# A change to a kernel

A Trainium2 kernel in Tile. Each change is traced through the code before it is run; then its result is given, and at the end why.

## The inputs

From the reference program:

~~~python
kernel_name = 'mk_recurrent_d1_jaxref_r8_1856e0'
~~~

The reference program's inputs, by name, type and shape:

~~~text
L0_attn_x: float32 [2, 1024, 512]
L0_attn_w_qkv: float32 [1536, 512]
L0_attn_b_qkv: float32 [1536]
L0_attn_w_out: float32 [512, 512]
L0_attn_b_out: float32 [512]
L0_ffn_w_gate: float32 [8, 170, 64]
L0_ffn_w_up: float32 [8, 170, 64]
L0_ffn_w_down: float32 [8, 64, 170]
~~~

## The kernel

This version passes the check below. Parts that the changes do not touch are left out, as marked.

~~~python
from contextlib import ExitStack
import numpy as np
import concourse.bass as bass
import concourse.tile as tile
from concourse import mybir
from concourse.masks import make_identity
from concourse._compat import with_exitstack
F32 = mybir.dt.float32
F32R = mybir.dt.float32r
BF16 = mybir.dt.bfloat16
AF = mybir.ActivationFunctionType
ALU = mybir.AluOpType
AX = mybir.AxisListType
PSUM = bass.MemoryType.PSUM
DRAM = bass.MemoryType.DRAM
P = 128
B, S, D = 2, 1024, 512
NT = B * S
H, HD = 32, 16
NG = H // 4
KD = D // P
C8, H8 = D // 8, 170
# ... lines 23 to 25 left out
BIG = 1e30
ROW_M, ROW_A = 16, 17
NR = 68
_TRIPLES = [(1, 2, 3), (1, 4, 5), (1, 7, 6), (2, 4, 6), (2, 5, 7), (3, 4, 7), (3, 6, 5)]
def octonion_terms():
# ... lines 31 to 40 left out
    for (j, i, k), sign in s.items():
        assert (i, k) not in terms
        terms[i, k] = (j, sign)
    assert len(terms) == 64
# ... lines 45 to 65 left out
):
    nc = tc.nc
    const = ctx.enter_context(tc.tile_pool(name="const", bufs=1))
    ident = const.tile([P, P], F32, name="ident")
    make_identity(nc, ident)
    eps = const.tile([P, 1], F32, name="eps")
    nc.gpsimd.memset(eps, EPS)
    xnT = const.tile([P, KD, NT], F32, name="xnT")
    dram = ctx.enter_context(tc.tile_pool(name="dram", bufs=1, space=DRAM))
    gate = dram.tile([NT // P, P, D], F32, name="gate")
    with ExitStack() as ff:
        wpool = ff.enter_context(tc.tile_pool(name="ffw", bufs=1))
        mg = wpool.tile([P, KD, HID], F32R, name="mg")
        mu = wpool.tile([P, KD, HID], F32R, name="mu")
        md = wpool.tile([P, NM, D], F32R, name="md")
        ones = wpool.tile([64, P], F32, name="ones")
        nc.gpsimd.memset(ones, 1.0)
        scale = {n: wpool.tile([P, 3], F32, name=f"sc_{n}") for n in "gud"}
        copies = [0]
        def signed_copy(dst, src, sign):
# ... lines 86 to 89 left out
            elif n == 3:
# ... lines 91 to 93 left out
        with tc.tile_pool(name="prep", bufs=2) as prep, tc.tile_pool(
            name="xin", bufs=6
        ) as xin, tc.tile_pool(name="nat", bufs=1) as natp, tc.tile_pool(
            name="ps_tr", bufs=3, space=PSUM
        ) as ps_tr, tc.tile_pool(name="ps_sum", bufs=2, space=PSUM) as ps_sum:
            def load_weight(src, name):
                w = prep.tile([P, HID], F32, tag="w", name=f"w_{name}", bufs=3)
# ... lines 101 to 103 left out
            def ternary(w, name):
                part = prep.tile([64, 1], F32, tag="part", name=f"part_{name}")
                nc.vector.tensor_reduce(
                    part, w[0:64, :], AX.X, ALU.add, apply_absolute_value=True
                )
                tot = ps_sum.tile([P, 1], F32, tag="tot", name=f"tot_{name}")
                nc.tensor.matmul(tot, lhsT=ones, rhs=part, start=True, stop=True)
                sc = scale[name]
# ... lines 112 to 117 left out
                nc.vector.scalar_tensor_tensor(w, w, sc[:, 1:2], q, ALU.is_gt, ALU.subtract)
            def expand_in(w, m):
                for kt in range(KD):
                    for k in range(8):
                        for r in range(2):
                            j, sign = TERMS[2 * kt + r, k]
                            signed_copy(
                                m[r * 64 : (r + 1) * 64, kt, k * H8 : (k + 1) * H8],
# ... lines 126 to 128 left out
            def expand_down(w):
# ... lines 130 to 139 left out
                for mt in range(NM):
                    fs = min(P, HID - mt * P)
                    pt = ps_tr.tile([P, 512], F32, tag="tr", name=f"ptd_{mt}")
                    for kp in range(4):
                        nc.tensor.transpose(
                            pt[:fs, kp * P : (kp + 1) * P],
                            nat[:, kp, mt * P : mt * P + fs],
                            ident,
                        )
                    nc.scalar.copy(md[:fs, mt, :], pt[:fs, :])
            def layer_norm(t):
                xt = xin.tile([P, D], F32, tag="xt", name=f"xt_{t}")
                nc.sync.dma_start(out=xt, in_=x[t * P : (t + 1) * P, :])
                st = prep.tile([P, 6], F32, tag="st", name=f"st_{t}")
                nc.vector.bn_stats(st, xt)
# ... lines 155 to 159 left out
                nc.vector.reciprocal(rs, sd)
                xn = xin.tile([P, D], F32, tag="xn", name=f"xn_{t}", bufs=3)
                nc.vector.tensor_scalar(xn, xt, mv[:, 0:1], rs, ALU.subtract, ALU.mult)
                pt = ps_tr.tile([P, KD, P], F32, tag="tr", name=f"ptx_{t}")
                for c in range(KD):
                    nc.tensor.transpose(pt[:, c, :], xn[:, c * P : (c + 1) * P], ident)
                nc.scalar.copy(xnT[:, :, t * P : (t + 1) * P], pt)
            al_dram = dram.tile([2, H, S], F32, name="al_dram")
            al = natp.tile([H, S], F32, tag="al", name="al")
            nc.scalar.dma_start(out=al, in_=calibi)
            al2 = natp.tile([H, 2, S], F32R, tag="al2", name="al2")
            nc.vector.tensor_copy(al2[:, 0, :], al)
            nc.vector.tensor_tensor(al2[:, 1, :], al, al2[:, 0, :].bitcast(F32), ALU.subtract)
            for n in range(2):
                nc.sync.dma_start(out=al_dram[n], in_=al2[:, n, :].bitcast(F32))
# ... lines 175 to 187 left out
        with tc.tile_pool(name="xs", bufs=2) as xs, tc.tile_pool(
            name="hid", bufs=3
        ) as hid, tc.tile_pool(name="ps_g", bufs=2, space=PSUM) as ps_g, tc.tile_pool(
            name="ps_u", bufs=2, space=PSUM
        ) as ps_u, tc.tile_pool(name="ps_d", bufs=1, space=PSUM) as ps_d:
            NB = NT // 512
            halves, downs = {}, {}
            def split(tb):
                src = xnT[:, :, tb * 512 : (tb + 1) * 512]
                xh = xs.tile([P, KD, 512], F32R, tag="xh", name=f"xh_{tb}")
                xl = xs.tile([P, KD, 512], F32R, tag="xl", name=f"xl_{tb}")
                nc.gpsimd.tensor_copy(xh, src)
                nc.vector.tensor_tensor(xl, src, xh, ALU.subtract)
                halves[tb] = (xh, xl)
            def gate_up(tb, mt):
                fs = min(P, HID - mt * P)
                rows = slice(mt * P, mt * P + fs)
                pg = ps_g.tile([P, 512], F32, tag="pg", name=f"pg_{tb}_{mt}")
                pu = ps_u.tile([P, 512], F32, tag="pu", name=f"pu_{tb}_{mt}")
                for ps, m in ((pg, mg), (pu, mu)):
                    for kt in range(KD):
                        for n, part in enumerate(halves[tb]):
                            nc.tensor.matmul(
                                ps[:fs, :],
                                lhsT=m[:, kt, rows],
                                rhs=part[:, kt, :],
                                start=(kt == 0 and n == 0),
                                stop=(kt == KD - 1 and n == 1),
                            )
                sg = hid.tile([P, 512], F32, tag="sg", name=f"sg_{tb}_{mt}")
                nc.scalar.activation(sg[:fs, :], pg[:fs, :], AF.Silu, scale=scale["g"][:fs, 0:1])
                h = hid.tile([P, 512], F32, tag="h", name=f"h_{tb}_{mt}")
                nc.vector.scalar_tensor_tensor(
                    h[:fs, :], pu[:fs, :], scale["u"][:fs, 0:1], sg[:fs, :], ALU.mult, ALU.mult
                )
                hh = hid.tile([P, 512], F32R, tag="hh", name=f"hh_{tb}_{mt}")
                hl = hid.tile([P, 512], F32R, tag="hl", name=f"hl_{tb}_{mt}")
                nc.scalar.copy(hh[:fs, :], h[:fs, :])
                nc.gpsimd.tensor_tensor(hl[:fs, :], h[:fs, :], hh[:fs, :], ALU.subtract)
                downs[tb, mt] = (hh, hl)
            def down(tb, mt):
                fs = min(P, HID - mt * P)
                if mt == 0:
                    downs[tb] = [
                        ps_d.tile([P, 512], F32, tag=f"pd{st}", name=f"pd_{tb}_{st}")
                        for st in range(4)
                    ]
                parts = downs.pop((tb, mt))
                for st, pd in enumerate(downs[tb]):
                    for n, part in enumerate(parts):
                        nc.tensor.matmul(
                            pd,
                            lhsT=part[:fs, st * P : (st + 1) * P],
# ... lines 241 to 244 left out
                if mt == NM - 1:
                    for st, pd in enumerate(downs[tb]):
                        ga = hid.tile([P, 512], F32, tag="ga", name=f"ga_{tb}_{st}", bufs=2)
                        nc.scalar.activation(ga, pd, AF.Silu, scale=scale["d"][:, 0:1])
                        nc.sync.dma_start(out=gate[tb * 4 + st], in_=ga)
            split(0)
            work = [(tb, mt) for tb in range(NB) for mt in range(NM)]
            for n, (tb, mt) in enumerate(work):
                if mt == 4 and tb + 1 < NB:
                    split(tb + 1)
                gate_up(tb, mt)
                if n:
                    down(*work[n - 1])
            down(*work[-1])
    aw = ctx.enter_context(tc.tile_pool(name="aw", bufs=1))
    wqp = ctx.enter_context(tc.tile_pool(name="wqp", bufs=1))
    stg = ctx.enter_context(tc.tile_pool(name="stg", bufs=2))
    vp = ctx.enter_context(tc.tile_pool(name="vp", bufs=2))
    pp = ctx.enter_context(tc.tile_pool(name="pp", bufs=2))
    op = ctx.enter_context(tc.tile_pool(name="op", bufs=2))
    wk = ctx.enter_context(tc.tile_pool(name="wk", bufs=2))
    spill = ctx.enter_context(tc.tile_pool(name="spill", bufs=2, space=DRAM))
    ps_e = ctx.enter_context(tc.tile_pool(name="ps_e", bufs=3, space=PSUM))
    ps_x = ctx.enter_context(tc.tile_pool(name="ps_x", bufs=2, space=PSUM))
    ps_o = ctx.enter_context(tc.tile_pool(name="ps_o", bufs=1, space=PSUM))
    ps_m = ctx.enter_context(tc.tile_pool(name="ps_m", bufs=2, space=PSUM))
    NP = NG // 2
    VC = HD + 1
    wq_raw, wq_tiles = {}, {}
    def load_wq(gp):
        t = wqp.tile([P, 2, KD, 2, 4, 32], F32, tag="wqr", name=f"wqr_{gp[0]}_{gp[1]}")
        for n in range(2):
            nc.sync.dma_start(
                out=t[:, n].rearrange("p k w h e -> p (k w h e)"), in_=wqk[2 * gp[1] + n]
            )
        wq_raw[gp] = t
    def compact_wq(gp):
        t = wq_raw.pop(gp)
        w = wqp.tile([P, KD, 2, P], F32, tag="wq", name=f"wq_{gp[0]}_{gp[1]}")
        for n in range(2):
            for k in range(KD):
                nc.gpsimd.tensor_copy(
                    w[:, k, :, n * 64 : (n + 1) * 64].rearrange("p w (h d) -> p w h d", d=HD),
                    t[:, n, k, :, :, 0:HD],
                )
        wq_tiles[gp] = w
    wv_sb = aw.tile([P, KD, D], F32, name="wv_sb")
    nc.scalar.dma_start(out=wv_sb, in_=wv.rearrange("(k p) n -> p k n", p=P))
    load_wq((0, 0))
    bqk_sb = aw.tile([P, 2, NP], F32, name="bqk_sb")
    for n in range(2):
        for i in range(4):
            nc.scalar.dma_start(
                out=bqk_sb[n * 64 + i * HD : n * 64 + (i + 1) * HD, :, :],
                in_=bqk[i * 32 : i * 32 + HD, :].rearrange(
                    "d (w g n) -> d w g n", w=2, n=2
                )[:, :, :, n],
            )
    bv_sb = aw.tile([P, D], F32, name="bv_sb")
    nc.sync.dma_start(out=bv_sb, in_=bv.partition_broadcast(P))
    mask = aw.tile([P, 512], F32, name="mask")
    nc.scalar.dma_start(out=mask, in_=cmask)
    bo_sb = aw.tile([P, D], F32, name="bo_sb")
    nc.sync.dma_start(out=bo_sb, in_=bo.partition_broadcast(P))
    wo_sb = aw.tile([P, KD, D], F32, name="wo_sb")
    nc.scalar.dma_start(out=wo_sb, in_=wo.rearrange("(k p) n -> p k n", p=P))
    ident16 = aw.tile([P, P], BF16, name="ident16")
    make_identity(nc, ident16)
    mask16 = aw.tile([P, P], BF16, name="mask16")
    nc.gpsimd.memset(mask16, 0.0)
    nc.gpsimd.affine_select(
        out=mask16,
        in_=mask16,
        pattern=[[1, P]],
        compare_op=ALU.is_ge,
        fill=-BIG,
        base=0,
        channel_multiplier=-1,
    )
    q_stack, k_stack = [], []
    for n in range(2):
        q = aw.tile([P, 4, S], F32R, name=f"q_stack{n}")
        nc.gpsimd.memset(q[64:66].bitcast(F32), 1.0)
        q_stack.append(q)
        k = aw.tile([P, 4, S], F32R, name=f"k_stack{n}")
# ... lines 330 to 344 stand in the diff
                    rhs=wv_sb[:, c, hh * 256 : (hh + 1) * 256],
# ... lines 346 to 361 stand in the diff
                    for w in range(2)
                ]
# ... lines 364 to 379 stand in the diff
            nc.vector.scalar_tensor_tensor(
                st[:, 1, :], ps, bias, st[:, 0, :].bitcast(F32), ALU.add, ALU.subtract
            )
            nc.sync.dma_start(
                out=parts[b, gp][which][:, :, c * 512 : (c + 1) * 512].rearrange(
                    "l p n -> p l n"
# ... lines 386 to 425 stand in the diff
                nc.vector.tensor_reduce(pm, ps, AX.X, ALU.max)
                return
            scr = wk.tile([P, 512], F32, tag="scr", name=f"scr_{b}_{g}_{t}_{i}", bufs=1)
            nc.vector.tensor_tensor_reduce(
                out=scr[:, :n],
                in0=ps[:, :n],
                in1=mask[:, 512 - n : 512],
                scale=1.0,
                scalar=pm if qc else -3.0e38,
                op0=ALU.add,
                op1=ALU.max,
# ... lines 437 to 640 stand in the diff
    pos = np.arange(1 - S, 1, dtype=np.float32)
    alibi = np.float32(4.0) * (slopes[:, None] * pos[None, :])
    onehot = np.zeros((H, NG, P), np.float32)
    for h in range(H):
        onehot[h, h // 4, 32 * (h % 4) + ROW_A] = 1.0
    mask = np.where(
        np.arange(512)[None, :] - 384 > np.arange(P)[:, None], np.float32(-BIG), np.float32(0.0)
    ).astype(np.float32)
    sel = np.zeros((P, 2, 4, HD), np.float32)
    for i in range(4):
        sel[32 * i + HD, 0, i, :] = 1.0
        for d in range(HD):
            sel[32 * i + d, 1, i, d] = 1.0
    return {
        "cmask": mask,
        "calibi": alibi.astype(np.float32),
        "conehot": onehot.reshape(H, NG * P),
        "csel": sel.reshape(P, 128),
    }
def _layout(i):
    a = {k: np.asarray(v) for k, v in i.items()}
    w, bias = a["L0_attn_w_qkv"], a["L0_attn_b_qkv"]
    wqk = np.zeros((NG, P, KD, 2, 4, 32), w.dtype)
    wqk[..., :HD] = w[: 2 * D].reshape(2, NG, 4, HD, KD, P).transpose(1, 5, 4, 0, 2, 3)
    bqk = np.zeros((4, 32, 2, NG), bias.dtype)
    bqk[:, :HD] = bias[: 2 * D].reshape(2, NG, 4, HD).transpose(2, 3, 0, 1)
    bqk[:, ROW_A, 0, :] = 1.0
    bqk[:, ROW_M, 1, :] = -1.0
    return {
        "x": a["L0_attn_x"].reshape(NT, D),
        "wqk": wqk.reshape(NG, P, KD * 2 * P),
        "wv": w[2 * D :].T,
        "wo": a["L0_attn_w_out"].T,
        "bqk": bqk.reshape(P, 2 * NG),
        "bv": bias[2 * D :],
        "bo": a["L0_attn_b_out"],
        "wg": a["L0_ffn_w_gate"].transpose(2, 0, 1).reshape(C8, HID),
        "wu": a["L0_ffn_w_up"].transpose(2, 0, 1).reshape(C8, HID),
        "wd": a["L0_ffn_w_down"].transpose(1, 0, 2).reshape(C8, HID),
        **_constants(),
    }
def kernel(**inputs):
    import concourse.bacc as bacc
    from concourse.bass_utils import run_bass_kernel_spmd as run
    nc = bacc.Bacc("TRN2", target_bir_lowering=False, num_devices=1)
    arrays, args = {}, []
    for name, v in _layout(inputs).items():
        v = np.ascontiguousarray(v)
        arrays[f"in_{name}_dram"] = v
        args.append(
            nc.dram_tensor(
                f"in_{name}_dram", v.shape, mybir.dt.from_np(v.dtype), kind="ExternalInput"
            ).ap()
        )
    args.append(nc.dram_tensor("out_0_dram", (NT, D), F32, kind="ExternalOutput").ap())
    with tile.TileContext(nc) as tc:
        kernel_body(tc, *args)
    r = run(nc, [arrays], core_ids=[0])
    return r.results[0]["out_0_dram"].reshape(B, S, D)
~~~

## The check

Each version is built for the chip and then run in the instruction-level simulator with its race detector on. The run must end, and the outputs must be finite and agree with the reference within bounds. A version can fail by a data race, a semaphore race, a deadlock, NaN or inf, wrong values, a read of memory that it has not written, or a refusal by the build. The simulator fills memory that was never written with NaN and refuses most reads of bytes that still belong to an earlier tile. Tile gives a tile its slot at its first write; tiles of one tag take their slots in the order in which the code first writes them, while other ready work may be reordered; a deadlock over slots is found when the kernel is built. The race detector takes semaphore waits and drains, with what follows from them, as order. Queue order serves between TensorE's matmuls and transposes, except in the row-tile case below; on another engine it does not order a compute instruction's write after an earlier compute instruction's read, whatever the distance. It also counts as data races, when nothing orders them, two engines on one PSUM bank and 32-partition quadrant, reads included; two matmuls from different row tiles of one tiling mode into one bank and quadrant; and two Pool instructions in which different Q7 cores both read or both write the same 16 partitions, the cores being counted from each operand's start partition. A wait on an engine's compute instruction covers its earlier compute instructions. Most reads of SBUF or PSUM bytes last written under another tensor's name are refused, padding included.

## Change 1, to the kernel above

~~~diff
--- before.py
+++ after.py
@@ -330,15 +330,19 @@
         nc.gpsimd.memset(k[64:68].bitcast(F32), -1.0)
         k_stack.append(k)
     v_tiles, o_tiles, parts = {}, {}, {}
-    def v_steps(b, hh):
-        def clear():
-            v = vp.tile([P, 8, 16 * VC + 16], F32, tag="v", name=f"v_{b}_{hh}")
-            v_tiles[b, hh] = v
-            nc.gpsimd.memset(v, 1.0)
-        def project(kt):
-            v = v_tiles[b, hh]
-            ps = ps_m.tile([P, 512], F32, tag="m", name=f"pv_{b}_{hh}_{kt}")
-            for c in range(KD):
+    def pe(ins):
+        return tc.keep_in_program_order(ins)
+    def v_items(b, hh):
+        box = {}
+        def product(kt, c):
+            if kt == 0 and c == 0:
+                v = vp.tile([P, 8, 16 * VC + 16], F32, tag="v", name=f"v_{b}_{hh}")
+                v_tiles[b, hh] = v
+                nc.gpsimd.memset(v, 1.0)
+            if c == 0:
+                box[kt] = ps_m.tile([P, 512], F32, tag="m", name=f"pv_{b}_{hh}_{kt}")
+            ps = box[kt]
+            pe(
                 nc.tensor.matmul(
                     ps[:, 0:256],
                     lhsT=xnT[:, c, b * S + kt * P : b * S + (kt + 1) * P],
@@ -346,16 +350,25 @@
                     start=(c == 0),
                     stop=(c == KD - 1),
                 )
-            nc.vector.tensor_tensor(
-                v[:, kt, 0 : 16 * VC].rearrange("p (h e) -> p h e", e=VC)[:, :, 0:HD],
-                ps[:, 0:256].rearrange("p (h d) -> p h d", d=HD),
-                bv_sb[:, hh * 256 : (hh + 1) * 256].rearrange("p (h d) -> p h d", d=HD),
-                ALU.add,
-            )
-        return [clear] + [lambda kt=kt: project(kt) for kt in range(8)]
-    def qk_steps(b, gp):
-        def project(which, c):
-            if which == 0 and c == 0:
+            )
+            if c == KD - 1:
+                nc.vector.tensor_tensor(
+                    v_tiles[b, hh][:, kt, 0 : 16 * VC].rearrange("p (h e) -> p h e", e=VC)[
+                        :, :, 0:HD
+                    ],
+                    ps[:, 0:256].rearrange("p (h d) -> p h d", d=HD),
+                    bv_sb[:, hh * 256 : (hh + 1) * 256].rearrange("p (h d) -> p h d", d=HD),
+                    ALU.add,
+                )
+        return [
+            (1024, lambda kt=kt, c=c: product(kt, c), "v" if c == KD - 1 else None)
+            for kt in range(8)
+            for c in range(KD)
+        ]
+    def qk_items(b, gp):
+        box = {}
+        def product(which, c, kt):
+            if (which, c, kt) == (0, 0, 0):
                 compact_wq((b, gp))
                 parts[b, gp] = [
                     spill.tile([2, P, S], F32, tag=f"sp{w}", name=f"sp_{b}_{gp}_{w}")
@@ -364,16 +377,20 @@
                 n = b * NP + gp + 1
                 if n < B * NP:
                     load_wq((n // NP, n % NP))
-            w = wq_tiles[b, gp]
-            ps = ps_m.tile([P, 512], F32, tag="m", name=f"pqk_{b}_{gp}_{which}_{c}")
-            for kt in range(KD):
+            if kt == 0:
+                box["ps"] = ps_m.tile([P, 512], F32, tag="m", name=f"pqk_{b}_{gp}_{which}_{c}")
+            ps = box["ps"]
+            pe(
                 nc.tensor.matmul(
                     ps,
-                    lhsT=w[:, kt, which, :],
+                    lhsT=wq_tiles[b, gp][:, kt, which, :],
                     rhs=xnT[:, kt, b * S + c * 512 : b * S + (c + 1) * 512],
                     start=(kt == 0),
                     stop=(kt == KD - 1),
                 )
+            )
+            if kt < KD - 1:
+                return
             bias = bqk_sb[:, which, gp : gp + 1]
             st = stg.tile([P, 2, 512], F32R, tag="st", name=f"st_{b}_{gp}_{which}_{c}")
             nc.scalar.activation(st[:, 0, :], ps, AF.Identity, bias=bias)
@@ -386,40 +403,43 @@
                 ),
                 in_=st.bitcast(F32),
             )
-        return [lambda w=w, c=c: project(w, c) for w in range(2) for c in range(2)]
-    def fill_steps(b, g):
+        return [
+            (2048, lambda w=w, c=c, kt=kt: product(w, c, kt), "qk" if kt == KD - 1 else None)
+            for w in range(2)
+            for c in range(2)
+            for kt in range(KD)
+        ]
+    def fill(b, g):
         n = (b * NG + g) % 2
-        def step():
-            q, k = parts[b, g // 2]
-            lo = (g % 2) * 64
-            def heads(t, l):
-                return t[l, lo : lo + 64, :].rearrange("(h d) n -> d h n", d=HD)
-            for r in range(4):
-                rows = slice(r * HD, (r + 1) * HD)
-                nc.sync.dma_start(out=q_stack[n][rows].bitcast(F32), in_=heads(q, r // 2))
-                nc.sync.dma_start(out=k_stack[n][rows].bitcast(F32), in_=heads(k, r % 2))
-            nc.sync.dma_start(
-                out=k_stack[n][64:66].bitcast(F32), in_=al_dram[:, 4 * g : 4 * g + 4, :]
-            )
-        return [step]
-    def max_steps(b, g, qc):
+        q, k = parts[b, g // 2]
+        lo = (g % 2) * 64
+        def heads(t, l):
+            return t[l, lo : lo + 64, :].rearrange("(h d) n -> d h n", d=HD)
+        for r in range(4):
+            rows = slice(r * HD, (r + 1) * HD)
+            nc.sync.dma_start(out=q_stack[n][rows].bitcast(F32), in_=heads(q, r // 2))
+            nc.sync.dma_start(out=k_stack[n][rows].bitcast(F32), in_=heads(k, r % 2))
+        nc.sync.dma_start(
+            out=k_stack[n][64:66].bitcast(F32), in_=al_dram[:, 4 * g : 4 * g + 4, :]
+        )
+    def max_items(b, g, qc):
         q, k = q_stack[(b * NG + g) % 2], k_stack[(b * NG + g) % 2]
         tiles = {}
-        def begin():
-            tiles["mx"] = wk.tile([P, 4, 4], F32, tag="mx", name=f"mx_{b}_{g}_{qc}")
-            tiles["part"] = wk.tile([P, 16], F32, tag="part", name=f"mp_{b}_{g}_{qc}")
         def step(tl, i, c):
             if (tl, i, c) == (0, 0, 0):
-                begin()
+                tiles["mx"] = wk.tile([P, 4, 4], F32, tag="mx", name=f"mx_{b}_{g}_{qc}")
+                tiles["part"] = wk.tile([P, 16], F32, tag="part", name=f"mp_{b}_{g}_{qc}")
             t = 4 * qc + tl
             n = 512 if c < qc else (tl + 1) * P
             ps = ps_x.tile([P, 512], F32, tag="x", name=f"s1_{b}_{g}_{t}_{c}_{i}")
-            nc.tensor.matmul(
-                ps[:, :n],
-                lhsT=q[0:66, i, t * P : (t + 1) * P],
-                rhs=k[0:66, i, c * 512 : c * 512 + n],
-                start=True,
-                stop=True,
+            pe(
+                nc.tensor.matmul(
+                    ps[:, :n],
+                    lhsT=q[0:66, i, t * P : (t + 1) * P],
+                    rhs=k[0:66, i, c * 512 : c * 512 + n],
+                    start=True,
+                    stop=True,
+                )
             )
             pm = tiles["part"][:, tl * 4 + i : tl * 4 + i + 1]
             if c < qc:
@@ -437,204 +457,361 @@
                 accum_out=tiles["mx"][:, tl, i : i + 1],
             )
         return [
-            lambda tl=tl, i=i, c=c: step(tl, i, c)
+            (512 if c < qc else (tl + 1) * P, lambda tl=tl, i=i, c=c: step(tl, i, c))
             for tl in range(4)
             for c in range(qc + 1)
             for i in range(4)
         ], tiles
-    def place_steps(b, g, qc, tiles):
+    def split_max(b, g, qc, tiles):
+        mx = tiles["mx"]
+        rm = wk.tile([P, 4, 4, 2], F32, tag="rm", name=f"rm_{b}_{g}_{qc}")
+        tiles["rm"] = rm
+        nc.vector.tensor_copy(rm[:, :, :, 0].bitcast(F32R), mx)
+        nc.vector.tensor_tensor(rm[:, :, :, 1], mx, rm[:, :, :, 0], ALU.subtract)
+    def place_max(b, g, qc, tiles):
         q = q_stack[(b * NG + g) % 2]
-        def split():
-            mx = tiles["mx"]
-            rm = wk.tile([P, 4, 4, 2], F32, tag="rm", name=f"rm_{b}_{g}_{qc}")
-            tiles["rm"] = rm
-            nc.vector.tensor_copy(rm[:, :, :, 0].bitcast(F32R), mx)
-            nc.vector.tensor_tensor(rm[:, :, :, 1], mx, rm[:, :, :, 0], ALU.subtract)
-        def turn():
-            ps = ps_m.tile([P, 512], F32, tag="m", name=f"pm_{b}_{g}_{qc}")
-            for tl in range(4):
+        ps = ps_m.tile([P, 512], F32, tag="m", name=f"pm_{b}_{g}_{qc}")
+        for tl in range(4):
+            pe(
                 nc.tensor.transpose(
                     ps[0:8, tl * P : (tl + 1) * P],
                     tiles["rm"][:, tl].rearrange("p h l -> p (h l)"),
                     ident,
                 )
-            mr = wk.tile([8, 512], F32R, tag="mr", name=f"mr_{b}_{g}_{qc}")
-            nc.scalar.copy(mr, ps[0:8, :])
-            for i in range(4):
-                nc.sync.dma_start(
-                    out=q[66:68, i, qc * 512 : (qc + 1) * 512].bitcast(F32),
-                    in_=mr[2 * i : 2 * i + 2, :].bitcast(F32),
-                )
-        return split, turn
-    def attend_steps(b, g, qc, late):
+            )
+        mr = wk.tile([8, 512], F32R, tag="mr", name=f"mr_{b}_{g}_{qc}")
+        nc.scalar.copy(mr, ps[0:8, :])
+        for i in range(4):
+            nc.sync.dma_start(
+                out=q[66:68, i, qc * 512 : (qc + 1) * 512].bitcast(F32),
+                in_=mr[2 * i : 2 * i + 2, :].bitcast(F32),
+            )
+    p_tiles, po_tiles = {}, {}
+    def width(qc, kt):
+        return 512 - max(0, kt * P - qc * 512)
+    def exp_step(b, g, qc, kt, i):
         n = (b * NG + g) % 2
         q, k = q_stack[n], k_stack[n]
-        last = 4 * qc + 3
-        tiles = {}
-        def scores(kt, i):
-            if i == 0:
-                tiles[kt] = pp.tile([P, 4, 512], F32, tag="p", name=f"p_{b}_{g}_{qc}_{kt}")
-            n0 = max(0, kt * P - qc * 512)
-            w = 512 - n0
-            ps = ps_e.tile([P, 512], F32, tag="e", name=f"s2_{b}_{g}_{qc}_{kt}_{i}")
+        if i == 0:
+            p_tiles[b, g, qc, kt] = pp.tile(
+                [P, 4, 512], F32, tag="p", name=f"p_{b}_{g}_{qc}_{kt}"
+            )
+        w = width(qc, kt)
+        ps = ps_e.tile([P, 512], F32, tag="e", name=f"s2_{b}_{g}_{qc}_{kt}_{i}")
+        pe(
             nc.tensor.matmul(
                 ps[:, :w],
                 lhsT=k[0:NR, i, kt * P : (kt + 1) * P],
-                rhs=q[0:NR, i, qc * 512 + n0 : (qc + 1) * 512],
+                rhs=q[0:NR, i, (qc + 1) * 512 - w : (qc + 1) * 512],
                 start=True,
                 stop=(kt < 4 * qc),
             )
-            if kt >= 4 * qc:
-                nc.tensor.matmul(ps[:, 0:P], lhsT=ident16, rhs=mask16, start=False, stop=True)
-            nc.scalar.activation(tiles[kt][:, i, :w], ps[:, :w], AF.Exp, scale=0.25)
-        def values(kt):
-            if kt == 0:
-                tiles["po"] = ps_o.tile([P, 512], F32, tag="po", name=f"po_{b}_{g}_{qc}")
-            n0 = max(0, kt * P - qc * 512)
-            v = v_tiles[b, g // 4]
-            pr = tiles.pop(kt)
-            for i in range(4):
-                h = (g % 4) * 4 + i
+        )
+        if kt >= 4 * qc:
+            pe(nc.tensor.matmul(ps[:, 0:P], lhsT=ident16, rhs=mask16, start=False, stop=True))
+        nc.scalar.activation(p_tiles[b, g, qc, kt][:, i, :w], ps[:, :w], AF.Exp, scale=0.25)
+    def value_step(b, g, qc, kt):
+        last = 4 * qc + 3
+        if kt == 0:
+            po_tiles[b, g, qc] = ps_o.tile([P, 512], F32, tag="po", name=f"po_{b}_{g}_{qc}")
+        po = po_tiles[b, g, qc]
+        w = width(qc, kt)
+        v = v_tiles[b, g // 4]
+        pr = p_tiles.pop((b, g, qc, kt))
+        for i in range(4):
+            h = (g % 4) * 4 + i
+            pe(
                 nc.tensor.matmul(
-                    tiles["po"][32 * i : 32 * i + 32, n0:512],
+                    po[32 * i : 32 * i + 32, 512 - w : 512],
                     lhsT=v[:, kt, h * VC : h * VC + 32],
-                    rhs=pr[:, i, : 512 - n0],
+                    rhs=pr[:, i, :w],
                     start=(kt == 0),
                     stop=(kt == last),
                 )
-        def copy_out():
+            )
+        if kt == last:
             posb = wk.tile([P, 512], F32, tag="posb", name=f"posb_{b}_{g}_{qc}", bufs=1)
-            nc.scalar.copy(posb, tiles["po"])
-            tiles["posb"] = posb
-        def normalise():
-            if g == 0:
-                o_tiles[b, qc] = op.tile([P, 4, D], F32, tag="o", name=f"o_{b}_{qc}")
-            pt = ps_m.tile([P, 4, 4, 32], F32, tag="m", name=f"pt_{b}_{g}_{qc}")
-            for tl in range(4):
+            nc.scalar.copy(posb, po)
+            po_tiles[b, g, qc] = posb
+    def normalise(b, g, qc):
+        posb = po_tiles.pop((b, g, qc))
+        if g == 0:
+            o_tiles[b, qc] = op.tile([P, 4, D], F32, tag="o", name=f"o_{b}_{qc}")
+        pt = ps_m.tile([P, 4, 4, 32], F32, tag="m", name=f"pt_{b}_{g}_{qc}")
+        for tl in range(4):
+            pe(
                 nc.tensor.transpose(
                     pt[:, tl, :, :].rearrange("p h e -> p (h e)"),
-                    tiles["posb"][:, tl * P : (tl + 1) * P],
+                    posb[:, tl * P : (tl + 1) * P],
                     ident,
                 )
-            rl = wk.tile([P, 4, 4, 1], F32, tag="rl", name=f"rl_{b}_{g}_{qc}")
-            nc.vector.reciprocal(rl, pt[:, :, :, HD : HD + 1])
-            nc.vector.tensor_tensor(
-                o_tiles[b, qc][:, :, g * 64 : (g + 1) * 64].rearrange(
-                    "p t (h d) -> p t h d", d=HD
-                ),
-                pt[:, :, :, 0:HD],
-                rl.to_broadcast([P, 4, 4, HD]),
-                ALU.mult,
-            )
-        def drain():
-            steps, late[:] = list(late), []
-            for s in steps:
-                s()
-        steps = []
-        for kt in range(last + 1):
-            for i in range(4):
-                steps.append(lambda kt=kt, i=i: scores(kt, i))
-            if kt == 0:
-                steps.append(drain)
-            else:
-                steps.append(lambda kt=kt: values(kt - 1))
-        def leave():
-            late.append(lambda: values(last))
-            late.append(copy_out)
-            late.append(normalise)
-        return steps + [leave]
-    def out_steps(b):
-        turned = {}
+            )
+        rl = wk.tile([P, 4, 4, 1], F32, tag="rl", name=f"rl_{b}_{g}_{qc}")
+        nc.vector.reciprocal(rl, pt[:, :, :, HD : HD + 1])
+        nc.vector.tensor_tensor(
+            o_tiles[b, qc][:, :, g * 64 : (g + 1) * 64].rearrange(
+                "p t (h d) -> p t h d", d=HD
+            ),
+            pt[:, :, :, 0:HD],
+            rl.to_broadcast([P, 4, 4, HD]),
+            ALU.mult,
+        )
+    def out_items(b, qc):
+        turned, box = {}, {}
         def turn(t):
             pt = ps_m.tile([P, 512], F32, tag="m", name=f"pot_{b}_{t}")
             for c in range(KD):
-                nc.tensor.transpose(
-                    pt[:, c * P : (c + 1) * P],
-                    o_tiles[b, t // 4][:, t % 4, c * P : (c + 1) * P],
-                    ident,
+                pe(
+                    nc.tensor.transpose(
+                        pt[:, c * P : (c + 1) * P],
+                        o_tiles[b, qc][:, t % 4, c * P : (c + 1) * P],
+                        ident,
+                    )
                 )
             oT = wk.tile([P, KD, P], F32, tag="oT", name=f"oT_{b}_{t}")
             nc.scalar.copy(oT.rearrange("p c q -> p (c q)"), pt)
             turned[t] = oT
-        def step(t):
-            if t == 0:
-                turn(0)
-            if t + 1 < S // P:
-                turn(t + 1)
-            oT = turned.pop(t)
+        def product(t, c):
             n = b * (S // P) + t
-            xt = wk.tile([P, D], F32, tag="xr", name=f"xr_{n}", bufs=1)
-            nc.sync.dma_start(out=xt, in_=x[n * P : (n + 1) * P, :])
-            ga = wk.tile([P, D], F32, tag="ga", name=f"gi_{n}", bufs=1)
-            nc.sync.dma_start(out=ga, in_=gate[n])
-            ps = ps_m.tile([P, 512], F32, tag="m", name=f"pout_{n}")
-            for c in range(KD):
+            if c == 0:
+                xt = wk.tile([P, D], F32, tag="xr", name=f"xr_{n}", bufs=1)
+                nc.sync.dma_start(out=xt, in_=x[n * P : (n + 1) * P, :])
+                ga = wk.tile([P, D], F32, tag="ga", name=f"gi_{n}", bufs=1)
+                nc.sync.dma_start(out=ga, in_=gate[n])
+                ps = ps_m.tile([P, 512], F32, tag="m", name=f"pout_{n}")
+                box["now"] = (xt, ga, ps)
+            xt, ga, ps = box["now"]
+            pe(
                 nc.tensor.matmul(
                     ps,
-                    lhsT=oT[:, c, :],
+                    lhsT=turned[t][:, c, :],
                     rhs=wo_sb[:, c, :],
                     start=(c == 0),
                     stop=(c == KD - 1),
                 )
+            )
+            if c < KD - 1:
+                return
             y = wk.tile([P, D], F32, tag="y", name=f"y_{n}", bufs=1)
             nc.vector.tensor_tensor(y, ps, bo_sb, ALU.add)
             nc.gpsimd.tensor_tensor(y, y, ga, ALU.mult)
             nc.gpsimd.tensor_tensor(y, y, xt, ALU.add)
             nc.sync.dma_start(out=out[n * P : (n + 1) * P, :], in_=y)
-        return [lambda t=t: step(t) for t in range(S // P)]
-    def merge(*lists):
-        keyed = []
-        for n, (steps, end) in enumerate(lists):
-            for k, s in enumerate(steps):
-                keyed.append(((k + 0.5) / len(steps) * end, n, k, s))
-        for _, _, _, s in sorted(keyed, key=lambda e: e[:3]):
-            s()
+        items = []
+        for t in range(4 * qc, 4 * qc + 4):
+            if t % 4 == 0:
+                items.append((512, lambda t=t: turn(t), "t"))
+            if t % 4 < 3:
+                items.append((512, lambda t=t: turn(t + 1), "t"))
+            for c in range(KD):
+                items.append(
+                    (2048, lambda t=t, c=c: product(t, c), "out" if c == KD - 1 else None)
+                )
+        return items
     units = [(b, g, qc) for b in range(B) for g in range(NG) for qc in range(2)]
     NU = len(units)
-    fillers = {u: [] for u in range(-1, NU)}
-    def spread(steps, first, last):
-        first, last = max(first, -1), max(last, -1)
-        for k, s in enumerate(steps):
-            fillers[first + k * (last - first + 1) // len(steps)].append(s)
+    exps = [(u, kt, i) for u in range(NU) for kt in range(4 * units[u][2] + 4) for i in range(4)]
+    vals = [(u, kt) for u in range(NU) for kt in range(4 * units[u][2] + 4)]
+    maxs, mtiles = [], []
+    for u in range(NU):
+        its, t = max_items(*units[u])
+        mtiles.append(t)
+        maxs += [(u, n, len(its), cost, emit) for n, (cost, emit) in enumerate(its)]
+    size = [4 * (1280 + 2048 * qc) for _, _, qc in units]
+    at = [sum(size[:u]) for u in range(NU + 1)]
+    at += [at[-1] + size[0], at[-1] + 2 * size[0]]
+    side = []
+    def add(items, first, last, ok):
+        first, last = max(first, -2), max(last, -1)
+        lo = at[first] if first >= 0 else first * size[1]
+        hi = at[last] if last >= 0 else 0
+        total = sum(it[0] for it in items)
+        done = 0
+        for it in items:
+            side.append((lo + (hi - lo) * done / total, ok, it))
+            done += it[0]
+    E, V, M = [0], [0], [0]
+    normed = set()
+    filled = set()
+    wants = {n: [] for n in range(B * NG)}
+    def unit_of(lst, n):
+        return lst[n][0] if n < len(lst) else NU
     for b in range(B):
         for hh in range(2):
-            u = b * 2 * NG + hh * NG
-            spread(v_steps(b, hh), u - 8, u - 1)
+            n = 2 * b + hh
+            u = 8 * n
+            add(
+                v_items(b, hh),
+                u - 7,
+                u - 1,
+                lambda n=n: n < 2 or unit_of(vals, V[0]) >= 8 * (n - 1),
+            )
         for gp in range(NP):
-            u = b * 2 * NG + 4 * gp
-            spread(qk_steps(b, gp), u - 6, u - 3)
-        for g in range(NG):
-            u = 2 * (b * NG + g)
-            spread(fill_steps(b, g), u - 2, u - 2)
-    tail = []
-    for b in range(B):
-        u = (b + 1) * 2 * NG
-        for k, s in enumerate(out_steps(b)):
-            at = u - 1 + (k + 1) // 3
-            (fillers[at] if at < NU else tail).append(s)
-    for s in fillers[-1]:
-        s()
-    late = []
-    m, tiles = max_steps(*units[0])
-    for s in m:
-        s()
-    for s in place_steps(*units[0], tiles):
-        s()
-    for u in range(NU):
-        m, place = [], ()
-        if u + 1 < NU:
-            m, tiles = max_steps(*units[u + 1])
-            split, turn = place_steps(*units[u + 1], tiles)
-            place = (split, lambda: None, lambda: None, turn)
-        merge(
-            (attend_steps(*units[u], late), 1.0),
-            (m + list(place), 0.8),
-            (fillers[u], 1.0),
-        )
-    for s in late:
-        s()
-    for s in tail:
-        s()
+            n = b * NP + gp
+            u = 4 * n
+            add(
+                qk_items(b, gp),
+                u - 6,
+                u - 3,
+                lambda n=n: n < 2 or 2 * n - 3 in filled,
+            )
+        for qc in range(2):
+            u = (b + 1) * 2 * NG + qc
+            add(out_items(b, qc), u - 1, u, lambda b=b, qc=qc: (b, NG - 1, qc) in normed)
+    order = sorted(range(len(side)), key=lambda n: side[n][0])
+    heads, seen = [], set()
+    for n in order:
+        if n in seen:
+            continue
+        k = n
+        while k > 0 and side[k - 1][2][2] is None:
+            k -= 1
+        while True:
+            if k not in seen:
+                seen.add(k)
+                heads.append(k)
+            if side[k][2][2] is not None:
+                break
+            k += 1
+    side = [side[n] for n in heads]
+    done_qk, due_out = [0], {}
+    now = [0.0]
+    act, dve = [0.0], [0.0]
+    e_free, x_free, m_free = [0.0] * 3, [0.0] * 2, [0.0] * 2
+    o_free = [0.0]
+    p_ready, placed, fill_at = {}, {}, {}
+    turns, norms = [], []
+    HELD = 1e12
+    S_ = [0]
+    def take(pool):
+        pool.sort()
+        return pool
+    def run_act(t, cost):
+        act[0] = max(act[0], t) + cost
+        return act[0]
+    def run_dve(t, cost):
+        dve[0] = max(dve[0], t) + cost
+        return dve[0]
+    qk_done = []
+    def try_fill():
+        n = len(filled)
+        if n >= B * NG or len(qk_done) <= n // 2:
+            return
+        if n >= 2 and unit_of(exps, E[0]) < 2 * (n - 1):
+            return
+        fill(n // NG, n % NG)
+        filled.add(n)
+        fill_at[n] = max(now[0], qk_done[n // 2]) + 8000
+    while E[0] < len(exps) or V[0] < len(vals) or S_[0] < len(side) or norms:
+        try_fill()
+        pos = at[NU + 1]
+        if E[0] < len(exps):
+            u, kt, i = exps[E[0]]
+            pos = at[u] + sum(4 * width(units[u][2], k) for k in range(kt)) + i * width(
+                units[u][2], kt
+            )
+        best = None
+        def offer(ready, rank, go):
+            nonlocal best
+            start = max(ready, now[0])
+            key = (start if start > now[0] + 60 else now[0], rank)
+            if best is None or key < best[0]:
+                best = (key, start, go)
+        if turns:
+            u, ready = turns[0]
+            def go(u=u):
+                turns.pop(0)
+                place_max(*units[u], mtiles[u])
+                now[0] += 500
+                take(m_free)[0] = run_act(now[0] + 100, 600)
+                placed[u] = m_free[0] + 3500
+            offer(max(ready, min(m_free)), 0, go)
+        if norms:
+            u, ready = norms[0]
+            b, g, qc = units[u]
+            if g > 0 or b == 0 or due_out.get((b - 1, qc), 0) == 4:
+                def go(u=u):
+                    norms.pop(0)
+                    normalise(*units[u])
+                    normed.add(units[u])
+                    now[0] += 500
+                    take(m_free)[0] = run_dve(now[0] + 100, 600)
+                offer(max(ready, min(m_free)), 1, go)
+        if V[0] < len(vals) and vals[V[0]] in p_ready:
+            u, kt = vals[V[0]]
+            def go(u=u, kt=kt):
+                value_step(*units[u], kt)
+                V[0] += 1
+                now[0] += 4 * width(units[u][2], kt) * 0.5
+                if kt == 4 * units[u][2] + 3:
+                    o_free[0] = run_act(now[0] + 100, 600)
+                    norms.append((u, o_free[0] + 100))
+            vready = p_ready[u, kt] + 100
+            if kt == 0:
+                vready = max(vready, o_free[0])
+            offer(vready, 2, go)
+        if S_[0] < len(side):
+            due, ok, (cost, emit, kind) = side[S_[0]]
+            if ok():
+                def go(cost=cost, emit=emit, kind=kind):
+                    emit()
+                    S_[0] += 1
+                    now[0] += cost * 0.45
+                    if HELD not in m_free:
+                        take(m_free)[0] = HELD
+                    if kind is None:
+                        return
+                    if kind == "v":
+                        end = run_dve(now[0] + 100, 450)
+                    elif kind == "qk":
+                        end = run_dve(run_act(now[0] + 100, 700), 750)
+                        done_qk[0] += 1
+                        if done_qk[0] % 4 == 0:
+                            qk_done.append(end + 4000)
+                    elif kind == "t":
+                        end = run_act(now[0] + 100, 600)
+                    else:
+                        end = run_dve(now[0] + 100, 700)
+                        n = sum(due_out.values())
+                        key = (n // 8, n % 8 // 4)
+                        due_out[key] = due_out.get(key, 0) + 1
+                    m_free[m_free.index(HELD)] = end
+                offer(0 if HELD in m_free else min(m_free), 3 if pos >= due else 6, go)
+        if M[0] < len(maxs):
+            u, n, count, cost, emit = maxs[M[0]]
+            g = u // 2
+            if g in filled and (n or u < 2 or u - 2 in placed):
+                mpos = at[u] + (at[u + 1] - at[u]) * n / count
+                def go(u=u, n=n, count=count, cost=cost, emit=emit):
+                    emit()
+                    M[0] += 1
+                    now[0] += cost * 0.46
+                    end = run_dve(now[0] + 100, cost * 1.1 + 190)
+                    take(x_free)[0] = end
+                    if n == count - 1:
+                        split_max(*units[u], mtiles[u])
+                        turns.append((u, run_dve(end, 400) + 100))
+                lead = size[1] + size[0] * 0.6
+                rank = 4 if mpos < pos + lead else 5.5
+                offer(max(fill_at[g], min(x_free)), rank, go)
+        if E[0] < len(exps):
+            u, kt, i = exps[E[0]]
+            cell = E[0] // 4
+            if u in placed and V[0] >= cell - 1:
+                def go(u=u, kt=kt, i=i):
+                    b, g, qc = units[u]
+                    w = width(qc, kt)
+                    exp_step(b, g, qc, kt, i)
+                    E[0] += 1
+                    now[0] += w * 0.46 + (100 if kt >= 4 * qc else 0)
+                    end = run_act(now[0] + 100, w * 0.86 + 70)
+                    take(e_free)[0] = end
+                    if i == 3:
+                        p_ready[u, kt] = end
+                offer(max(placed[u] if kt == 0 else 0, min(e_free)), 5, go)
+        assert best is not None
+        now[0] = max(now[0], best[1])
+        best[2]()
 def _constants():
     m = np.arange(1, H + 1, dtype=np.float32) * np.float32(8 / H)
     slopes = (np.float32(1.0) / np.power(np.float32(2.0), m)).astype(np.float32)
~~~

### Trace

1. Hunks in order.
 - `pe` wraps TensorE instructions in `tc.keep_in_program_order`; `v_steps` becomes `v_items` (tag "v", PSUM tag "m").
 - `qk_items` splits each projection into 4 single matmuls; tags "wq" and "wqr" (pool `wqp`, bufs=1), "sp0"/"sp1" (bufs=2), "st", "m".
 - `fill` is now a direct call writing `q_stack`/`k_stack`; `max_items`, `split_max`, `place_max` use tags "mx", "part", "rm", "mr", "x", "m".
 - `exp_step`, `value_step`, `normalise` use "p", "e", "po", "posb", "m", "o".
 - `out_items` is per `(b, qc)`: tags "oT", "xr", "ga", "y", "m".
 - The driver (`fillers`, `merge`) is replaced by a due-sorted `side` list and a greedy timing loop choosing emission order.

2. P tiles. Does `exp_step` run too far ahead of `value_step`? "p" has 2 slots. An exp of cell c is offered only if `V[0] >= cell - 1`, so cells 0..c-2 have had their values emitted before cell c takes a slot. At c=2, V is at least 1, so cell 0 is popped. Two slots suffice in PE order.

3. PSUM tag "m", 2 slots. A side group holds one slot from its first matmul to its evacuation, marked `HELD`. `place_max` or `normalise` can come between; each allocates one tile and evacuates it at once, so the other slot turns over. That needs only one open side group at a time. The regrouping loop walks back `while k > 0 and side[k - 1][2][2] is None` and forward to an item with a kind, so a whole group is contiguous. "turn" items are groups of one. Only one is open.

4. V reuse. v number 2 takes the slot of number 0, read by units 0..7. `ok` asks `unit_of(vals, V[0]) >= 8 * (n - 1)`, which is 8 for n=2. Closed. Stack reuse: `try_fill` returns while `unit_of(exps, E[0]) < 2 * (n - 1)`, so group n-2 (units up to 2n-3) has all its exps emitted; its max products precede them through `placed`.

5. Now the due positions. `size` is 5120 for qc=0 and 13312 for qc=1; `at[1] = 5120`. `add` clamps with `first, last = max(first, -2), max(last, -1)`.
 - qk n=0 (u=0): first -6 becomes -2, last -3 becomes -1. lo = -2*13312 = -26624, hi = 0. 16 items, step 1664.
 - qk n=1 (u=4): first = -2, last = 1. lo = -26624, hi = at[1] = 5120. Step 31744/16 = 1984.
 - v n=0: lo = -26624, hi = 0, 32 items, step 832.
 The two qk lists start at the same position. In the old driver `spread` appended whole lists in turn to `fillers[-1]`, so they did not mix. Do they mix here?

6. Sorting is stable in append order. The items at -26624 are v(0,0) item 0, qk(0,0) item 0, qk(0,1) item 0. Each pulls its group whole: v group 0, then qk(0,0) group 0 (which 0, c 0), then qk(0,1) group 0. The second group of qk(0,0) starts at item 4, due -26624+6656 = -19968; that of qk(0,1) at -18688; third groups at -13312 and -10752; fourth at -6656 and -2816. So the lists alternate: 0,1,0,1,0,1,0,1. `ok` is true for both, since `n < 2`.

7. Consequence for "wq". `compact_wq((0, 0))` writes wq_0_0; then `load_wq((0, 1))` is issued, so `wq_raw.pop((0, 1))` succeeds in Python. Next `compact_wq((0, 1))` allocates `wqp.tile(..., tag="wq")` with bufs=1 and writes it by `nc.gpsimd.tensor_copy`. Is wq_0_0 finished? No: groups 1 to 3 of qk(0,0) still read `lhsT=wq_tiles[b, gp][:, kt, which, :]` with gp=0, and they are emitted later. The slot is released only after all accessors of wq_0_0, so the copies into wq_0_1 wait for those 12 matmuls.

8. Can those matmuls go ahead? The matmuls of qk(0,1) group 0 read wq_0_1 and stand before qk(0,0) group 1 in emission order. All are wrapped in `pe(...)`, that is `keep_in_program_order`, so TensorE may not hoist the later ones. Cycle: copies into wq_0_1 wait for the release of wq_0_0; the release waits for matmul qk(0,0) group 1; that stands behind matmul qk(0,1) group 0; that waits for wq_0_1. Nothing breaks it. The builder of `keep_in_program_order` is not printed; the name says it binds order among wrapped instructions.

9. A second result of the mix: `done_qk[0] % 4 == 0` counts groups of any gp. After four groups (two of each pair), `qk_done` has one entry and `len(qk_done) <= n // 2` is 1 <= 0, false, so `fill(0, 0)` is emitted. It reads `q, k = parts[0, 0]`; at that point only `which=0` has been stored. `k` (sp1) has no writer emitted yet, so the k-stack DMAs read a DRAM tile not yet written. If the build got through, this would be an unwritten read.

10. Remaining places. For n>=2, `2 * n - 3 in filled` covers the fills of n-2. Later qk lists: n=2 starts at at[2], after n=1 ends at at[1], so no mix there. `normalise` at b=1, g=0 waits for `due_out == 4`, and o slots number two; the out items of b=0 come under `(b, NG - 1, qc) in normed`. These hold in the emission order.

11. Weighing: the slot cycle over tag "wq" (step 8) is certain on every schedule once PE order is bound, and is found while the build places slots, before any simulation. The early fill (step 9) would come second, in the run, unless the builder already rejects a read of a tile with no writer. The forecast is a deadlock over the single "wq" slot.

Verdict before the run: it deadlocks (chance of passing: 4 in 100).

### Result

The version deadlocked.

~~~text
DeadlockException: Deadlock detected!
Tile xr_1_6634 (needed by I-6635, InstDMACopy from kernel.py::578) is waiting for a slot of tag 'xr' of pool 'wk' (bufs=1); all of that tag's slots are held by xr_0_6469.
Tile gi_1_6636 (needed by I-6637, InstDMACopy from kernel.py::580) is waiting for a slot of tag 'ga' of pool 'wk' (bufs=1); all of that tag's slots are held by gi_0_6471.
Tile v_1_0_4853 (needed by I-4854, InstMemset from kernel.py::341) is waiting for a slot of tag 'v' of pool 'vp' (bufs=2); all of that tag's slots are held by v_0_0_2366, v_0_1_2560.
Tile wqr_0_2_2408 (needed by I-2409, InstDMACopy from kernel.py::277) is waiting for a slot of tag 'wqr' of pool 'wqp' (bufs=1); all of that tag's slots are held by wqr_0_1_2385.
Tile wq_0_1_2397 (needed by I-2398, InstTensorCopy from kernel.py::286) is waiting for a slot of tag 'wq' of pool 'wqp' (bufs=1); all of that tag's slots are held by wq_0_0_2374.
If the tiles on a line above must be live at the same time, raise bufs= for their tag or give some of them another tag.
  line 873, in kernel: with tile.TileContext(nc) as tc:
~~~

## Why change 1 failed

Another version passed the same check. Against the failing version:

~~~diff
--- before.py
+++ after.py
@@ -622,9 +622,8 @@
     at += [at[-1] + size[0], at[-1] + 2 * size[0]]
     side = []
     def add(items, first, last, ok):
-        first, last = max(first, -2), max(last, -1)
-        lo = at[first] if first >= 0 else first * size[1]
-        hi = at[last] if last >= 0 else 0
+        first, last = max(first, -2), max(last, -0.5)
+        lo, hi = (at[u] if u >= 0 else u * size[1] for u in (first, last))
         total = sum(it[0] for it in items)
         done = 0
         for it in items:
@@ -651,8 +650,8 @@
             u = 4 * n
             add(
                 qk_items(b, gp),
-                u - 6,
-                u - 3,
+                u - 6 if n > 1 else 2 * n - 2,
+                u - 3 if n else -0.5,
                 lambda n=n: n < 2 or 2 * n - 3 in filled,
             )
         for qc in range(2):
~~~

`wqp` has `bufs=1`, so tag "wq" has one slot. In `add`, `max(first, -2)` raises the start of list (0,0) from -6 to -2, where list (0,1) already starts (4 - 6), so both are due from -2*13312 = -26624. List (0,0) has groups due at -26624, -19968, -13312, -6656; list (0,1) at -26624, -18688, -10752, -2816. The sort therefore alternates them. `compact_wq((0, 1))` comes after one group of pair 0, while the 12 matmuls of its other three groups still need wq_0_0.

The first wq_0_1 matmuls stand before those 12, and `pe` calls `tc.keep_in_program_order`, which by its name keeps that order. The copies into wq_0_1 wait for the release of wq_0_0, which waits behind matmuls that need wq_0_1. The message prints this pair: wq_0_1_2397 waits, wq_0_0_2374 holds. wqr_0_2 waits because those copies still read wqr_0_1. The xr, ga and v lines are likely consequences.

The rule comes from code and message: with one slot and PE order fixed, every TensorE reader of the old tile must be emitted before the first TensorE reader of the new one.

The repair's `u - 6 if n > 1 else 2 * n - 2` starts n=0 at -26624 and n=1 at 0, and list 0 is due wholly before 0. The lists no longer mix, which cures the order. The old driver was protected because all four pair 0 steps went into `fillers[-1]` ahead of pair 1's.

On a chip. The build stops while the instructions are being ordered, so no program exists and nothing reaches a chip.

The trace in hindsight. The forecast was right and by the real cause: steps 5 to 8, with step 8 closing the cycle. One false remark, in step 5: `spread` "appended whole lists in turn to `fillers[-1]`". For pair 1 the range is -1 to 1, so its four steps went to -1, -1, 0 and 1; the lists still did not mix. The 1664 and 1984 spacings, the due positions and the 12 matmuls recount correctly.

Step 8 rested on a guess about `keep_in_program_order`, whose body is not printed. Step 9's early `fill(0, 0)` follows from the code but was not run: `done_qk` reaches 4 after two groups of each pair. The passing version does not have it, since the first four groups are all pair 0's.

To carry over. When work lists are merged by due position and TensorE order is pinned, compute the positions after clamping, and check that two lists sharing a `bufs=1` tag never interleave.
